# A change to a kernel

A Trainium2 kernel in raw Bass for eight cores. Each change is traced through the code before it is run; then its result is given, and at the end why.

## The inputs

The reference program's inputs, by name, type and shape, before any split over the cores:

~~~text
L0_attn_x: float32 [4, 4096, 1024]
L0_attn_Wd: float32 [1024, 1024]
L0_attn_bd: float32 [1024]
L0_attn_Wi: float32 [1024, 1024]
L0_attn_bi: float32 [1024]
L0_attn_gamma: float32 [1024]
L0_attn_beta: float32 [1024]
L0_ffn_router_w: float32 [1024, 8]
L0_ffn_w1: float32 [8, 1024, 4096]
L0_ffn_b1: float32 [8, 4096]
L0_ffn_w2: float32 [8, 4096, 1024]
L0_ffn_b2: float32 [8, 1024]
L0_ffn_gamma: float32 [8, 1024]
L0_ffn_beta: float32 [8, 1024]
~~~

## The kernel

This version passes the check below. Parts that the changes do not touch are left out, as marked.

~~~python
import numpy as np
from contextlib import ExitStack
import concourse.bass as bass
import concourse.mybir as mybir
from concourse.bass import IndirectOffsetOnAxis
from concourse.bass_utils import run_bass_kernel_spmd
F32 = mybir.dt.float32
BF16 = mybir.dt.bfloat16
I32 = mybir.dt.int32
U32 = mybir.dt.uint32
AF = mybir.ActivationFunctionType
ALU = mybir.AluOpType
AX = mybir.AxisListType
D = 1024
FC = 8
FF = 4096
E = 8
T_ALL = 4096
T_OWN = 2048
ST = 512
NT = T_ALL // ST
OWN0 = NT // 2
NU = T_ALL // 128
NV = T_OWN // 128
U0 = NU - NV
BLK = 256
NB = (2 * T_OWN + E * (BLK - 1)) // BLK
NCH = 16
CH = 2048
NCA = 12
# ... lines 31 to 42 left out
def constants():
# ... lines 44 to 51 left out
    c[:, C_TOK:C_P] = p + 128 * np.arange(NV)
    c[:, C_P:] = p
    return c
def build_nc():
    nc = bass.Bass("TRN2", target_bir_lowering=False)
    def din(name, shape):
        return nc.dram_tensor(name, shape, F32, kind="ExternalInput").ap()
# ... lines 59 to 64 left out
    abet = din("abet", [1, D])
    rw = din("rw", [128, FC * E])
    w1t = din("w1t", [E * NCH * 128, CH])
    w2t = din("w2t", [E * NCH * 128, CH])
# ... lines 69 to 72 left out
    ids = nc.dram_tensor("ids_scr", [E * T_OWN, 2], F32, kind="Internal").ap()
# ... lines 74 to 77 left out
    def sem(name):
        return stack.enter_context(nc.semaphore(name))
    def sems(name, n):
        return [sem(f"{name}{i}") for i in range(n)]
    def sb(name, shape, dt, scope=stack):
        return scope.enter_context(nc.sbuf_tensor(name, shape, dt))
    idb, cst, gbl, lrw = sem("idb"), sem("cst"), sem("gbl"), sem("lrw")
    wdi, w1p, w1q, w2p = sems("wdi", FC), sem("w1p"), sem("w1q"), sems("w2p", 4)
    xl, xp_ld, xo, xns = sems("xl", XB), sems("xp_ld", 4), sems("xo", 4), sems("xns", 3)
    idz, dmp, scat = sem("idz"), sem("dmp"), sem("scat")
    idl, xgl, b1l, rowl, yadd = sems("idl", 3), sems("xgl", 3), sems("b1l", 2), sem("rowl"), sem("yadd")
    w1l, w2l = sems("w1l", NCH), sems("w2l", NCH)
    xtt, dimm, stt_, rtt, rtr, rnk, cntm = (
        sem("xtt"), sem("dimm"), sem("stt_"), sem("rtt"), sem("rtr"), sem("rnk"), sem("cntm"))
    tT, w1m, w2m, w2h = sem("tT"), sem("w1m"), sem("w2m"), sem("w2h")
    xnd, xte, diev, xxd, xn2, rte, gsg, gel = (
        sem("xnd"), sem("xte"), sem("diev"), sem("xxd"), sem("xn2"), sem("rte"), sem("gsg"), sem("gel"))
    v_seq, v_init, sts, scn, mvs, ymid, mvm = (
        sem("v_seq"), sem("v_init"), sem("sts"), sem("scn"), sem("mvs"), sem("ymid"), sem("mvm"))
    lgv, dv, mvv, slv, cumv, tbx, tbw = (
        sem("lgv"), sem("dv"), sem("mvv"), sem("slv"), sem("cumv"), sem("tbx"), sem("tbw"))
    xTe, psv, yv = sem("xTe"), sem("psv"), sem("yv")
    bta, zer, p_seq, rsd, st2, idc = (
        sem("bta"), sem("zer"), sem("p_seq"), sem("rsd"), sem("st2"), sem("idc"))
    ident_f = sb("ident_f", [128, 128], F32)
    ident_b = sb("ident_b", [128, 128], BF16)
    lower_b = sb("lower_b", [128, 128], BF16)
    ones_b = sb("ones_b", [128, 128], BF16)
    cstf = sb("cstf", [128, C_N], F32)
    sel_c = sb("sel_c", [128, 1], F32)
    bd_c = sb("bd_c", [128, FC], F32)
    bi_c = sb("bi_c", [128, FC], F32)
    rw_b = sb("rw_b", [128, FC * E], BF16)
    cum = sb("cum", [128, E], BF16)
    cnt = sb("cnt", [128, E], F32)
# ... lines 113 to 116 left out
    rs1 = sb("rs1", [128, NU], F32)
    nm1 = sb("nm1", [128, NU], F32)
    rp1 = sb("rp1", [128, NV], F32)
    st2c = sb("st2c", [128, 2 * NV], F32)
    bst = sb("bst", [128, 12], F32)
    mv_s = [sb(f"mv_s{i}", [128, 2], F32) for i in range(2)]
    mv_m = [sb(f"mv_m{i}", [128, 2], F32) for i in range(2)]
    rss = [sb(f"rss{i}", [128, 1], F32) for i in range(2)]
# ... lines 125 to 128 left out
    lg = sb("lg", [128, E], F32)
    mx = sb("mx", [128, E], F32)
    ix = sb("ix", [128, E], U32)
    ixf = sb("ixf", [128, 2 * NV], F32)
    dgap = sb("dgap", [128, NV], F32)
    m12 = [sb(f"m12_{i}", [128, 2 * E], F32) for i in range(2)]
    mb = [sb(f"mb{i}", [128, E], BF16) for i in range(2)]
    rsel = sb("rsel", [128, 2 * E], F32)
    rsum = sb("rsum", [128, 2], F32)
    slot = sb("slot", [128, 2 * NV], I32)
    tg = sb("tg", [128, NV * 4], F32)
# ... lines 140 to 167 left out
    w1a = sb("w1a", [128, NCA * CH], BF16)
    pall = stack.enter_context(nc.psum_tensor("pall", [128, 4096], F32))
    def bank(i, n=1):
        return pall[:, i * 512:(i + n) * 512]
    ssm = ExitStack()
    wdi_b = sb("wdi_b", [128, 2 * FC * D], BF16, ssm)
# ... lines 174 to 176 left out
    dec = [sb(f"dec_{i}", [128, ST], F32, ssm) for i in range(2)]
    inj = [sb(f"inj_{i}", [128, ST], F32, ssm) for i in range(2)]
    states = [sb(f"states_{i}", [128, FC * ST], F32, ssm) for i in range(2)]
    xp = [sb(f"xp_{i}", [128, D], F32, ssm) for i in range(4)]
    xr = [sb(f"xr_{i}", [128, D], BF16, ssm) for i in range(3)]
    xn2T = [sb(f"xn2T_{i}", [128, D], BF16, ssm) for i in range(2)]
    gam_r = sb("gam_r", [128, D], F32, ssm)
    bet_r = sb("bet_r", [128, D], F32, ssm)
    ssm.close()
    ffn = ExitStack()
    w1b = sb("w1b", [128, (NCH - NCA) * CH], BF16, ffn)
    w2sb = sb("w2sb", [128, NCH * CH], BF16, ffn)
    hT = [sb(f"hT_{i}", [128, 32 * BLK], BF16, ffn) for i in range(2)]
    xrow = [[sb(f"xrow_{i}_{h}", [128, D], BF16, ffn) for h in range(2)] for i in range(3)]
    xT = sb("xT", [128, FC * BLK], BF16, ffn)
# ... lines 192 to 197 stand in the diff
        return idsb[:, (2 * j + h) * 2:(2 * j + h) * 2 + 2]
    with nc.Block() as block:
        @block.sync
        def _(y):
# ... lines 202 to 205 left out
            def load_xp(v):
                if v >= 4:
                    y.wait_ge(xo[v % 4], 16 * (v // 4))
                    y.wait_ge(xn2, v - 3)
                u = U0 + v
                y.dma_start(xp[v % 4][:], ssm_x[u * 128:(u + 1) * 128, :]).then_inc(xp_ld[v % 4], 16)
            def store_mid(v):
                y.wait_ge(ymid, v + 1)
                y.dma_start(out[v * 128:(v + 1) * 128, :], xp[v % 4][:]).then_inc(xo[v % 4], 16)
            def store_xn2(v):
                y.wait_ge(xn2, v + 1)
                y.dma_start(xn2d[v * 128:(v + 1) * 128, :], xr[v % 3][:]).then_inc(xns[v % 3], 16)
# ... lines 218 to 239 stand in the diff
            def then(ins):
                ins.then_inc(p_seq, 1)
                chain[0] += 1
                q.wait_ge(p_seq, chain[0])
            def root(of_mv, eps):
                then(q.tensor_scalar(p_h[:], of_mv[:, 1:2], eps, 0.5, ALU.add, ALU.mult))
                then(q.tensor_scalar(p_y[:].bitcast(I32), p_h[:].bitcast(I32), -0.5, SEED,
                                     ALU.mult, ALU.add))
                for i in range(3):
                    if i:
                        then(q.tensor_scalar(p_y[:], p_t[:], 1.5, p_y[:], ALU.subtract, ALU.mult))
                    then(q.tensor_scalar(p_t[:], p_y[:], p_h[:], p_y[:], ALU.mult, ALU.mult))
            def root_of_states(v):
                q.wait_ge(mvs, v + 1)
                root(mv_s[v % 2], EPS1)
                q.tensor_scalar(rss[v % 2][:], p_t[:], 1.5, p_y[:], ALU.subtract, ALU.mult
                                ).then_inc(rsd, 1)
                q.wait_ge(rsd, v + 1)
            def norm_of_xmid(v):
                to = st2c[:, 2 * v:2 * v + 2]
                q.wait_ge(mvm, v + 1)
                root(mv_m[v % 2], EPS1)
                then(q.tensor_scalar(to[:, 0:1], p_t[:], 1.5, p_y[:], ALU.subtract, ALU.mult))
                q.tensor_scalar(to[:, 1:2], mv_m[v % 2][:, 0:1], -1.0, to[:, 0:1],
# ... lines 264 to 277 stand in the diff
                    q.indirect_dma_start(
                        ids, IndirectOffsetOnAxis(slot[:, 2 * v + c:2 * v + c + 1], 0),
# ... lines 280 to 286 stand in the diff
            q.dma_start(lower_b[:], lower_dram).then_inc(lrw, 16)
# ... lines 288 to 315 stand in the diff
                    q.indirect_dma_start(id_of(j, h), None, ids,
                                         IndirectOffsetOnAxis(idxx[:, 2 * j + h:2 * j + h + 1], 0),
                                         bounds_check=slot_rows, oob_is_err=False).then_inc(idl[j % 3], 16)
            def tokens_of(j):
                q.wait_ge(idl[j % 3], 32 * (j // 3 + 1))
                q.tensor_copy(idxt[:, 2 * j:2 * j + 2],
                              idsb[:, 4 * j:4 * j + 4].rearrange("p (h w) -> p h w", h=2)[:, :, 1]
                              ).then_inc(idc, 1)
                q.wait_ge(idc, j + 1)
# ... lines 325 to 341 left out
            def add_out(j, halves):
                for h in halves:
                    at = 2 * j + h
                    then(q.tensor_scalar(idxo[:, at:at + 1], id_of(j, h)[:, 1:2], fil[:, at:at + 1],
                                         dump[:, at:at + 1], ALU.mult, ALU.add))
                for h in halves:
# ... lines 348 to 350 left out
                    q.indirect_dma_start(out, IndirectOffsetOnAxis(idxo[:, 2 * j + h:2 * j + h + 1], 0),
                                         tb[h][:], None, bounds_check=out_rows,
                                         compute_op=ALU.add).then_inc(yadd, 16)
            def gather_w(dst, table, signal, j, c):
                at = j * NCH + c
                q.indirect_dma_start(dst, None, table, IndirectOffsetOnAxis(idxw[:, at:at + 1], 0),
                                     bounds_check=w_rows, oob_is_err=False).then_inc(signal, 16)
            q.wait_ge(scat, 32 * NV)
            q.wait_ge(tbx, 1)
            gather_ids(0)
            gather_ids(1)
            for i in range(4):
                q.wait_ge(xo[i], 16 * (NV // 4))
            for i in range(3):
                q.wait_ge(xns[i], 16 * ((NV - i + 2) // 3))
            q.wait_ge(dmp, 32)
# ... lines 367 to 372 stand in the diff
                    gather_ids(i + 2)
                if i + 1 < NB:
                    tokens_of(i + 1)
# ... lines 376 to 386 left out
                if 1 <= i < NB:
                    for c in range(NCH):
                        q.wait_ge(w2m, NCH * (i - 1) + c + 1)
                        gather_w(w2sb[:, c * CH:(c + 1) * CH], w2t, w2l[c], i, c)
            q.wait_ge(yadd, 32 * NB)
        @block.tensor
        def _(t):
            def transpose_x(u):
# ... lines 395 to 400 stand in the diff
                                      xn[u % 2][:, kk * 128:(kk + 1) * 128], ident_b[:])
                ins.then_inc(xtt, 1)
            def products(k, m):
                if k == 0:
# ... lines 405 to 441 stand in the diff
                ins.then_inc(rtr, 1)
# ... lines 443 to 458 stand in the diff
                        t.wait_ge(xte, 4 * (k + 1))
                    products(k, 2 * s)
                if step == 20:
# ... lines 462 to 479 stand in the diff
            def transpose_block(j):
                t.wait_ge(xgl[j % 3], 32 * (j // 3 + 1))
                if j > 0:
                    t.wait_ge(xTe, j)
                to = bank(6, 2).bitcast(BF16)
                for kk in range(FC):
                    for h in range(2):
                        at = kk * BLK + h * 128
                        ins = t.transpose(to[:, at:at + 128],
                                          xrow[j % 3][h][:, kk * 128:(kk + 1) * 128], ident_b[:])
                ins.then_inc(tT, 1)
            def up(j):
                t.wait_ge(xTe, j + 1)
                for m in range(32):
# ... lines 494 to 504 left out
                    for kk in range(FC):
                        at = ((m % 2) * FC + kk) * 128
                        ins = t.matmul(pall[:, (m % 2) * 512:(m % 2) * 512 + BLK], w[:, at:at + 128],
                                       xT[:, kk * BLK:(kk + 1) * BLK],
                                       start=(kk == 0), stop=(kk == FC - 1))
                    ins.then_inc(w1m, 1)
            def down_half(j, kk, h):
                for dh in range(2):
                    at = kk * D + dh * 512
                    ins = t.matmul(bank(2 + 2 * h + dh),
                                   hT[j % 2][:, kk * BLK + h * 128:kk * BLK + (h + 1) * 128],
                                   w2sb[:, at:at + 512], start=(kk == 0), stop=(kk == 31))
                return ins
            def w2_there(j, c):
                if j > 0:
                    t.wait_ge(w2l[c], 16 * j)
                else:
                    t.wait_ge(w2p[c // 4], 16)
            def down(j):
# ... lines 524 to 526 left out
                for c in range(NCH):
                    w2_there(j, c)
                    for kk in (2 * c, 2 * c + 1):
                        for h in range(2):
                            ins = down_half(j, kk, h)
                    ins.then_inc(w2m, 1)
                    if c == 10 and j + 2 < NB:
                        transpose_block(j + 2)
            def last_down(j):
                t.wait_ge(gel, 32 * (j + 1))
                t.wait_ge(psv, 2 * j)
                for h in range(2):
                    for kk in range(32):
                        if h == 0 and kk % 2 == 0:
                            w2_there(j, kk // 2)
                        ins = down_half(j, kk, h)
                    ins.then_inc(w2h, 1)
# ... lines 544 to 551 left out
        def _(s):
            s.dma_start(bd_c[:], bd).then_inc(cst, 16)
            s.dma_start(bi_c[:], bi).then_inc(cst, 16)
# ... lines 555 to 557 left out
            s.dma_start(gam_r[:], agam[0].partition_broadcast(128)).then_inc(gbl, 16)
            s.dma_start(bet_r[:], abet[0].partition_broadcast(128)).then_inc(gbl, 16)
            def norm_x(u):
                s.wait_ge(sts, u // 4 + 1)
                if u >= 2:
                    s.wait_ge(xtt, u - 1)
                s.activation(xn[u % 2][:], x1[u % XB][:], AF.Identity, bias=nm1[:, u:u + 1],
                             scale=rs1[:, u:u + 1]).then_inc(xnd, 1)
            def keep_xT(u):
                k, sub = u // 4, u % 4
                s.wait_ge(xtt, u + 1)
                if k >= 2:
                    s.wait_ge(dimm, 16 * (k - 1))
                s.activation(
# ... lines 572 to 586 stand in the diff
                s.wait_ge(xp_ld[v % 4], 16 * (v // 4 + 1))
                s.activation(xp[v % 4][:], xp[v % 4][:], AF.Identity, bias=nm1[:, u:u + 1],
                             scale=rp1[:, v:v + 1]).then_inc(xxd, 1)
            def norm_xmid(v):
                s.wait_ge(st2, v + 1)
                if v >= 3:
                    s.wait_ge(xns[v % 3], 16 * (v // 3))
                    s.wait_ge(rtt, v - 2)
                s.activation(xr[v % 3][:], xp[v % 4][:], AF.Identity,
                             bias=st2c[:, 2 * v + 1:2 * v + 2], scale=st2c[:, 2 * v:2 * v + 1]
                             ).then_inc(xn2, 1)
            def keep_xn2T(v):
# ... lines 599 to 635 stand in the diff
                if i >= 2:
                    s.wait_ge(w2m, NCH * (i - 1))
                for m in range(32):
                    s.wait_ge(w1m, 32 * i + m + 1)
                    s.activation(hT[i % 2][:, m * BLK:(m + 1) * BLK],
                                 pall[:, (m % 2) * 512:(m % 2) * 512 + BLK], AF.Gelu,
                                 bias=b1c[i % 2][:, m:m + 1]).then_inc(gel, 1)
        @block.vector
        def _(v_):
            done = [None]
            count = {}
            def ends(ins, of=v_seq):
                count[of] = count.get(of, 0) + 1
                ins.then_inc(of, 1)
                done[0] = (of, count[of])
            def after():
                v_.wait_ge(*done[0])
            def moments(src, of_bst, to, signal=v_seq):
                after()
                ends(v_.bn_stats(of_bst[:, 0:6], src[:, 0:512]))
                ends(v_.bn_stats(of_bst[:, 6:12], src[:, 512:1024]))
                after()
                ends(v_.bn_aggr(to, of_bst[:]), signal)
            def moments_of_x(u):
                s = u % 4
                v_.wait_ge(xl[u % XB], 16 * (u // XB + 1))
                moments(x1[u % XB], bst, mv_x[:, 2 * s:2 * s + 2])
            def norms_of_x(g):
                m_ = mv_x[:].rearrange("p (s w) -> p s w", w=2)
                rs, nm = rs1[:, 4 * g:4 * g + 4], nm1[:, 4 * g:4 * g + 4]
                after()
                ends(v_.tensor_scalar(n_h[:], m_[:, :, 1], EPS1, 0.5, ALU.add, ALU.mult))
                after()
                ends(v_.tensor_scalar(n_y[:].bitcast(I32), n_h[:].bitcast(I32), -0.5, SEED,
                                      ALU.mult, ALU.add))
                for i in range(3):
                    after()
                    ends(v_.tensor_tensor(n_t[:], n_y[:], n_y[:], ALU.mult))
                    after()
                    ends(v_.tensor_tensor(n_t[:], n_t[:], n_h[:], ALU.mult))
                    after()
                    ends(v_.scalar_tensor_tensor(n_y[:] if i < 2 else rs, n_t[:], 1.5, n_y[:],
                                                 ALU.subtract, ALU.mult))
                after()
                if 4 * g >= U0:
                    ends(v_.tensor_scalar(rp1[:, 4 * g - U0:4 * g - U0 + 4], rs, 1.0, None, ALU.add))
                ends(v_.scalar_tensor_tensor(nm, m_[:, :, 0], -1.0, rs, ALU.mult, ALU.mult), sts)
            def scan(k, m):
                n = 8 * k + m
                if k == OWN0 and m == 0:
                    v_.wait_ge(cst, 80)
                    after()
                    ends(v_.tensor_scalar(carry[:], states[(k - 1) % 2][:, ST - 1::ST], sel_c[:, 0:1],
                                          None, ALU.mult))
# ... lines 690 to 692 left out
                v_.wait_ge(diev, 2 * n + 2)
# ... lines 694 to 697 left out
                else:
                    first = states[(k - 1) % 2][:, m * ST + ST - 1:m * ST + ST]
                ends(v_.tensor_tensor_scan(states[k % 2][:, m * ST:(m + 1) * ST], dec[n % 2][:],
# ... lines 701 to 716 stand in the diff
                moments(x, bst, mv_m[v % 2][:], mvm)
            def choose(v):
                m_ = m12[v % 2][:].rearrange("p (c e) -> p c e", c=2)
                two = ixf[:, 2 * v:2 * v + 2]
                v_.wait_ge(rtr, v + 1)
                ends(v_.tensor_copy(lg[:], pall[:, 4 * 512:4 * 512 + E]), lgv)
                after()
                ends(v_.max(mx[:], lg[:]))
                after()
                ends(v_.max_index(ix[:], mx[:], lg[:]))
                after()
                ends(v_.tensor_copy(two, ix[:, 0:2]))
                ends(v_.tensor_tensor(dgap[:, v:v + 1], mx[:, 0:1], mx[:, 1:2], ALU.subtract), dv)
                after()
                ends(v_.tensor_tensor(m_, cstf[:, C_IOTA:C_IOTA + E].unsqueeze(1).to_broadcast([128, 2, E]),
                                      two.unsqueeze(2).to_broadcast([128, 2, E]), ALU.is_equal))
                after()
                ends(v_.tensor_tensor(mb[v % 2][:], m_[:, 0], m_[:, 1], ALU.add), mvv)
            def place(v):
                m_ = m12[v % 2][:].rearrange("p (c e) -> p c e", c=2)
                r_ = rsel[:].rearrange("p (c e) -> p c e", c=2)
                v_.wait_ge(rnk, v + 1)
                ends(v_.tensor_tensor(cum[:], cum[:], mb[v % 2][:], ALU.add), cumv)
                ends(v_.tensor_tensor(
                    r_, pall[:, 4 * 512 + 64:4 * 512 + 64 + E].unsqueeze(1).to_broadcast([128, 2, E]), m_,
                    ALU.mult))
                after()
                ends(v_.tensor_reduce(rsum[:], r_, AX.X, ALU.add))
                after()
                ends(v_.scalar_tensor_tensor(slot[:, 2 * v:2 * v + 2], ixf[:, 2 * v:2 * v + 2],
                                             float(T_OWN), rsum[:], ALU.mult, ALU.add), slv)
            v_.memset(ones_b[:], 1.0)
            v_.memset(ones8[:], 1.0)
            ends(v_.memset(cum[:], 0.0), v_init)
            for u in range(4):
                moments_of_x(u)
            norms_of_x(0)
# ... lines 754 to 785 stand in the diff
                return a.rearrange("p (j e) -> p j e", e=E)
            scr = hT[1][:].bitcast(F32)
            le, oh, tj = (scr[:, i * NB * E:(i + 1) * NB * E] for i in range(3))
            cmpe = scr[:, 3 * NB * E:3 * NB * E + 56]
            v_.wait_ge(cntm, 1)
            after()
            ends(v_.tensor_copy(cnt[:], pall[:, 4 * 512 + 128:4 * 512 + 128 + E]))
            after()
            ends(v_.tensor_tensor(cmpe.rearrange("p (e i) -> p e i", e=E),
                                  cnt[:].unsqueeze(2).to_broadcast([128, E, 7]),
                                  cstf[:, C_THR:C_JJ].rearrange("p (e i) -> p e i", e=E), ALU.is_gt))
            after()
            ends(v_.tensor_reduce(nbe[:], cmpe.rearrange("p (e i) -> p e i", e=E), AX.X, ALU.add))
            after()
            ends(v_.tensor_scalar(nbe[:], nbe[:], 1.0, None, ALU.add))
            after()
            ends(v_.tensor_tensor_scan(inc_[:], ones8[:], nbe[:], 0.0, ALU.mult, ALU.add))
# ... lines 803 to 808 left out
            ends(v_.tensor_reduce(ej[:], grid(le), AX.X, ALU.add))
            ends(v_.tensor_tensor(grid(tj), grid(le), by_block(nbe[:]), ALU.mult))
# ... lines 811 to 813 left out
            ends(v_.tensor_reduce(exj[:], grid(tj), AX.X, ALU.add))
            after()
            ends(v_.tensor_tensor(grid(tj), grid(oh), by_block(cnt[:]), ALU.mult))
            ends(v_.scalar_tensor_tensor(r0[:], exj[:], -float(BLK), cstf[:, C_JV:C_HP], ALU.mult, ALU.add))
            after()
            ends(v_.tensor_reduce(nj[:], grid(tj), AX.X, ALU.add))
            ends(v_.scalar_tensor_tensor(row0[:], ej[:], float(T_OWN), r0[:], ALU.mult, ALU.add))
            after()
            ends(v_.tensor_tensor(rem[:], nj[:], r0[:], ALU.subtract))
            hp = cstf[:, C_HP:C_WC].unsqueeze(1).to_broadcast([128, NB, 2])
            def halves(a):
                return a[:].rearrange("p (j h) -> p j h", h=2)
            def per_half(a):
                return a[:].unsqueeze(2).to_broadcast([128, NB, 2])
            ends(v_.tensor_tensor(halves(idxf), per_half(row0), hp, ALU.add))
            after()
            ends(v_.tensor_tensor(halves(inv), hp, per_half(rem), ALU.is_ge))
            ends(v_.tensor_scalar(idxb1[:], ej[:], 128.0, cstf[:, C_P:C_N], ALU.mult, ALU.add))
            after()
            ends(v_.scalar_tensor_tensor(idxx[:], inv[:], float(BIG), idxf[:], ALU.mult, ALU.add), tbx)
# ... lines 834 to 836 left out
            ends(v_.tensor_scalar(chg[:, 1:NB], chg[:, 1:NB], -float(BIG), float(BIG), ALU.mult, ALU.add))
# ... lines 838 to 844 left out
            ends(v_.tensor_tensor(
                idxw[:].rearrange("p (j c) -> p j c", c=NCH)[:, 1:NB],
                wbase[:, 1:NB].unsqueeze(2).to_broadcast([128, NB - 1, NCH]),
                cstf[:, C_WC:C_TOK].unsqueeze(1).to_broadcast([128, NB - 1, NCH]), ALU.add), tbw)
            def keep_block(j):
# ... lines 850 to 852 left out
                ends(v_.tensor_copy(xT[:], bank(6, 2).bitcast(BF16)), xTe)
            def residual(j, h):
                after()
                ends(v_.tensor_tensor(tb[h][:], bank(2 + 2 * h, 2), rowc[:, 0:D], ALU.add))
                after()
                ends(v_.tensor_tensor(tb[h][:], tb[h][:], xrow[j % 3][h][:], ALU.add), psv)
            def normalise(j, h):
                y = rs2[:]
                moments(tb[h], bst2, mv2[:])
                after()
                ends(v_.tensor_scalar(v_h[:], mv2[:, 1:2], EPS2, 0.5, ALU.add, ALU.mult))
                ends(v_.scalar_tensor_tensor(tb[h][:], tb[h][:], mv2[:, 0:1], rowc[:, D:2 * D],
                                             ALU.subtract, ALU.mult))
                after()
                ends(v_.tensor_scalar(y.bitcast(I32), v_h[:].bitcast(I32), -0.5, SEED, ALU.mult, ALU.add))
                for _ in range(3):
                    after()
                    ends(v_.scalar_tensor_tensor(v_t[:], y, v_h[:], y, ALU.mult, ALU.mult))
                    after()
                    ends(v_.scalar_tensor_tensor(y, v_t[:], 1.5, y, ALU.subtract, ALU.mult))
                after()
                ends(v_.scalar_tensor_tensor(tb[h][:], tb[h][:], y, rowc[:, 2 * D:3 * D], ALU.mult, ALU.add))
                after()
                ends(v_.tensor_scalar(tb[h][:], tb[h][:], id_of(j, h)[:, 0:1], None, ALU.mult), yv)
            def finish(j):
                v_.wait_ge(w2m, NCH * (j + 1))
                v_.wait_ge(rowl, 16 * (j + 1))
                if j > 0:
                    v_.wait_ge(yadd, 32 * j)
                for h in range(2):
                    residual(j, h)
                for h in range(2):
                    normalise(j, h)
# ... lines 886 to 894 stand in the diff
                v_.wait_ge(w2h, h + 1)
                residual(NB - 1, h)
# ... lines 897 to 903 left out
def kernel(L0_attn_x, L0_attn_Wd, L0_attn_bd, L0_attn_Wi, L0_attn_bi,
# ... lines 905 to 915 left out
    common = {
# ... lines 917 to 920 left out
        "abet": np.ascontiguousarray(f32(L0_attn_beta).reshape(1, D)),
        "rw": np.ascontiguousarray(
            f32(L0_ffn_router_w).reshape(FC, 128, E).transpose(1, 0, 2)).reshape(128, FC * E),
        "w1t": np.ascontiguousarray(w1).reshape(E * NCH * 128, CH),
        "w2t": np.ascontiguousarray(w2).reshape(E * NCH * 128, CH),
# ... lines 926 to 945 left out
~~~

## The check

Each version is built for the chip and then run in the instruction-level simulator with its race detector on. The run must end, and the outputs must be finite and agree with the reference within bounds. A version can fail by a data race, a semaphore race, a deadlock, NaN or inf, wrong values, a read of memory that it has not written, or a refusal by the build. The simulator fills memory that was never written with NaN and refuses most reads of bytes that still belong to an earlier tile.

## Change 1, to the kernel above

~~~diff
--- before.py
+++ after.py
@@ -192,6 +192,9 @@
     b1c = [sb(f"b1c_{i}", [128, 32], F32, ffn) for i in range(2)]
     tb = [sb(f"tb_{h}", [128, D], F32, ffn) for h in range(2)]
     rowc = sb("rowc", [128, 3 * D], F32, ffn)
+    def tokens_psum(v):
+        b = pall[:].rearrange("p (b f) -> p b f", f=512)
+        return b[:, 5:7] if v % 2 == 0 else b[:, 3:8:4]
     def w1_chunk(c):
         return w1a[:, c * CH:(c + 1) * CH] if c < NCA else w1b[:, (c - NCA) * CH:(c - NCA + 1) * CH]
     def id_of(j, h):
@@ -218,22 +221,22 @@
             for u in range(6):
                 load_x(u)
             y.wait_ge(zer, 1)
-            y.dma_start(ids.rearrange("(p a) w -> p a w", p=128),
-                        tg[:, 0:2].unsqueeze(1).to_broadcast([128, 128, 2])).then_inc(idz, 16)
+            y.dma_start(ids.rearrange("(p a) w -> p (a w)", p=128), w1a[:, 0:512].bitcast(F32)
+                        ).then_inc(idz, 16)
             y.wait_ge(gbl, 32)
             for h in range(2):
                 y.dma_start(out[T_OWN + h * 128:T_OWN + (h + 1) * 128, :], bet_r[:]).then_inc(dmp, 16)
             for u in range(6, 10):
                 load_x(u)
-            for t in range(NU + 6):
+            for t in range(NU + 7):
                 if t + 10 < NU:
                     load_x(t + 10)
-                if 0 <= t - 21 < NV:
-                    store_mid(t - 21)
-                if 0 <= t - 17 < NV:
-                    load_xp(t - 17)
                 if 0 <= t - 22 < NV:
-                    store_xn2(t - 22)
+                    store_mid(t - 22)
+                if 0 <= t - 19 < NV:
+                    load_xp(t - 19)
+                if 0 <= t - 23 < NV:
+                    store_xn2(t - 23)
         @block.gpsimd
         def _(q):
             chain = [0]
@@ -264,14 +267,13 @@
                                 ALU.mult, ALU.mult).then_inc(st2, 1)
             def add_beta(v):
                 q.wait_ge(xxd, v + 1)
-                q.tensor_tensor(xp[v % 4][:], xp[v % 4][:], bet_r[:], ALU.add).then_inc(bta, 1)
+                q.dma_start(xp[v % 4][:], abet[0].partition_broadcast(128), accum_op=ALU.add
+                            ).then_inc(bta, 16)
             slot_rows, own_rows, b1_rows = (
                 q.to_reg(E * T_OWN - 1), q.to_reg(T_OWN - 1), q.to_reg(E * 128 - 1))
             w_rows, row_rows, out_rows = (
                 q.to_reg(E * NCH * 128 - 1), q.to_reg(E - 1), q.to_reg(T_OWN + BLK - 1))
             def scatter_ids(v):
-                if v == 0:
-                    q.wait_ge(idz, 16)
                 q.wait_ge(slv, v + 1)
                 q.wait_ge(gsg, v + 1)
                 for c in range(2):
@@ -280,7 +282,7 @@
                         tg[:, 4 * v + 2 * c:4 * v + 2 * c + 2], None, bounds_check=slot_rows,
                         oob_is_err=False).then_inc(scat, 16)
             q.dma_start(ident_b[:], ident_dram).then_inc(idb, 16)
-            q.memset(tg[:], 0.0).then_inc(zer, 1)
+            q.memset(w1a[:, 0:512], 0.0).then_inc(zer, 1)
             for m in range(FC):
                 q.dma_start(wdi_b[:, m * 2048:(m + 1) * 2048], WdWi[m * 128:(m + 1) * 128, :]
                             ).then_inc(wdi[m], 16)
@@ -288,28 +290,31 @@
             q.dma_start(rw_b[:], rw).then_inc(lrw, 16)
             q.memset(idsb[:], 0.0).then_inc(zer, 1)
             q.wait_ge(gbl, 32)
-            for t in range(NU + 8):
+            def first_w2(i):
+                q.dma_start(w2sb[:, i * 4 * CH:(i + 1) * 4 * CH].rearrange("p (c f) -> p c f", c=4),
+                            w2t[i * 512:(i + 1) * 512, :].rearrange("(c p) f -> p c f", p=128)
+                            ).then_inc(w2p[i], 16)
+            for t in range(NU + 10):
                 if 2 <= t < 2 + NCA:
                     c = t - 2
+                    if c == 0:
+                        q.wait_ge(idz, 16)
                     q.dma_start(w1_chunk(c), w1t[c * 128:(c + 1) * 128, :]).then_inc(w1p, 16)
+                if 0 <= t - 21 < NV:
+                    root_of_states(t - 21)
+                if 0 <= t - 22 < NV:
+                    norm_of_xmid(t - 22)
                 if 0 <= t - 20 < NV:
-                    root_of_states(t - 20)
-                if 0 <= t - 19 < NV:
-                    add_beta(t - 19)
-                if 0 <= t - 23 < NV:
-                    scatter_ids(t - 23)
+                    add_beta(t - 20)
+                if 0 <= t - 26 < NV:
+                    scatter_ids(t - 26)
                 if t == NU:
                     q.wait_ge(dimm, 16 * NT)
                     q.dma_start(w1b[:].rearrange("p (c f) -> p c f", c=NCH - NCA),
                                 w1t[NCA * 128:NCH * 128, :].rearrange("(c p) f -> p c f", p=128)
                                 ).then_inc(w1q, 16)
-                    for i in range(4):
-                        q.dma_start(
-                            w2sb[:, i * 4 * CH:(i + 1) * 4 * CH].rearrange("p (c f) -> p c f", c=4),
-                            w2t[i * 512:(i + 1) * 512, :].rearrange("(c p) f -> p c f", p=128)
-                        ).then_inc(w2p[i], 16)
-                if 0 <= t - 20 < NV:
-                    norm_of_xmid(t - 20)
+                if t in (NU + 2, NU + 4):
+                    first_w2((t - NU) // 2 - 1)
             q.wait_ge(zer, 2)
             def gather_ids(j):
                 for h in range(2):
@@ -367,6 +372,8 @@
             tokens_of(0)
             gather_x(0)
             gather_b1(0)
+            first_w2(2)
+            first_w2(3)
             q.wait_ge(tbw, 1)
             for i in range(NB + 2):
                 if i + 2 < NB:
@@ -395,6 +402,8 @@
                 t.wait_ge(xnd, u + 1)
                 if u > 0:
                     t.wait_ge(xte, u)
+                if u >= 28:
+                    t.wait_ge(rte, u - 27)
                 to = bank(0).bitcast(BF16)
                 for kk in range(FC):
                     ins = t.transpose(to[:, kk * 128:(kk + 1) * 128],
@@ -405,37 +414,37 @@
                     t.wait_ge(wdi[m], 16)
                 for which in range(2):
                     i = 16 * k + 2 * m + which
-                    if i >= 3:
-                        t.wait_ge(diev, i - 2)
+                    if i >= 2:
+                        t.wait_ge(diev, i - 1)
                     for kk in range(FC):
                         at = ((m * 2 + which) * FC + kk) * 128
-                        ins = t.matmul(bank(1 + i % 3), wdi_b[:, at:at + 128],
+                        ins = t.matmul(bank(1 + i % 2), wdi_b[:, at:at + 128],
                                        xnT[k % 2][:, kk * ST:(kk + 1) * ST],
                                        start=(kk == 0), stop=(kk == FC - 1))
                     ins.then_inc(dimm, 1)
             def transpose_states(v):
                 k, s = OWN0 + v // 4, v % 4
                 t.wait_ge(scn, 8 * (k + 1))
-                if v > 0:
-                    t.wait_ge(ymid, v)
+                if v >= 2:
+                    t.wait_ge(ymid, v - 1)
+                to = tokens_psum(v)
                 for m in range(FC):
                     at = m * ST + s * 128
-                    ins = t.transpose(pall[:, 5 * 512 + m * 128:5 * 512 + (m + 1) * 128],
+                    ins = t.transpose(to[:, m // 4, m % 4 * 128:(m % 4 + 1) * 128],
                                       states[k % 2][:, at:at + 128], ident_f[:])
                 ins.then_inc(stt_, 1)
             def transpose_xn2(v):
                 t.wait_ge(xn2, v + 1)
+                t.wait_ge(xte, min(v + 28, NU))
                 if v > 0:
                     t.wait_ge(rte, v)
-                to = bank(7).bitcast(BF16)
+                to = bank(0).bitcast(BF16)
                 for kk in range(FC):
                     ins = t.transpose(to[:, kk * 128:(kk + 1) * 128],
                                       xr[v % 3][:, kk * 128:(kk + 1) * 128], ident_b[:])
                 ins.then_inc(rtt, 1)
             def route(v):
                 t.wait_ge(rte, v + 1)
-                if v > 0:
-                    t.wait_ge(slv, v)
                 for kk in range(FC):
                     ins = t.matmul(pall[:, 4 * 512:4 * 512 + E], xn2T[v % 2][:, kk * 128:(kk + 1) * 128],
                                    rw_b[:, kk * E:(kk + 1) * E], start=(kk == 0), stop=(kk == FC - 1))
@@ -443,16 +452,16 @@
             def rank(v):
                 t.wait_ge(mvv, v + 1)
                 if v > 0:
-                    t.wait_ge(cumv, v)
+                    t.wait_ge(slv, v)
                 to = pall[:, 4 * 512 + 64:4 * 512 + 64 + E]
                 ins = t.matmul(to, lower_b[:], mb[v % 2][:], start=True, stop=(v == 0))
                 if v > 0:
                     ins = t.matmul(to, ones_b[:], cum[:], start=False, stop=True)
                 ins.then_inc(rnk, 1)
             t.wait_ge(idb, 16)
-            for u in range(4):
+            for u in range(5):
                 transpose_x(u)
-            for step in range(NU + 8):
+            for step in range(NU + 9):
                 k, s = step // 4, step % 4
                 if step < NU:
                     if s == 0:
@@ -462,18 +471,18 @@
                     t.wait_ge(cst, 80)
                     t.wait_ge(lrw, 32)
                     t.wait_ge(v_init, 1)
+                if 0 <= step - 25 < NV:
+                    rank(step - 25)
+                if 0 <= step - 24 < NV:
+                    route(step - 24)
                 if 0 <= step - 23 < NV:
-                    rank(step - 23)
-                if step + 4 < NU:
-                    transpose_x(step + 4)
+                    transpose_xn2(step - 23)
+                if step < NU:
+                    products(k, 2 * s + 1)
+                if step + 5 < NU:
+                    transpose_x(step + 5)
                 if 0 <= step - 20 < NV:
                     transpose_states(step - 20)
-                if 0 <= step - 21 < NV:
-                    transpose_xn2(step - 21)
-                if step < NU:
-                    products(k, 2 * s + 1)
-                if 0 <= step - 22 < NV:
-                    route(step - 22)
             t.wait_ge(slv, NV)
             t.matmul(pall[:, 4 * 512 + 128:4 * 512 + 128 + E], ones_b[:], cum[:],
                      start=True, stop=True).then_inc(cntm, 1)
@@ -572,15 +581,17 @@
                     xnT[k % 2][:].rearrange("p (kk t) -> p kk t", kk=FC)[:, :, sub * 128:(sub + 1) * 128],
                     bank(0).bitcast(BF16).rearrange("p (kk t) -> p kk t", kk=FC), AF.Copy
                 ).then_inc(xte, 1)
-            def gate_and_input(k, m):
+            def gate(k, m):
                 n = 8 * k + m
                 s.wait_ge(dimm, 2 * n + 1)
                 if n >= 2:
                     s.wait_ge(scn, n - 1)
-                s.activation(dec[n % 2][:], bank(1 + (2 * n) % 3), AF.Sigmoid, bias=bd_c[:, m:m + 1]
+                s.activation(dec[n % 2][:], bank(1), AF.Sigmoid, bias=bd_c[:, m:m + 1]
                              ).then_inc(diev, 1)
+            def injected(k, m):
+                n = 8 * k + m
                 s.wait_ge(dimm, 2 * n + 2)
-                s.activation(inj[n % 2][:], bank(1 + (2 * n + 1) % 3), AF.Identity, bias=bi_c[:, m:m + 1]
+                s.activation(inj[n % 2][:], bank(2), AF.Identity, bias=bi_c[:, m:m + 1]
                              ).then_inc(diev, 1)
             def skip_x(v):
                 u = U0 + v
@@ -599,37 +610,40 @@
                 s.wait_ge(rtt, v + 1)
                 if v >= 2:
                     s.wait_ge(rtr, v - 1)
-                s.activation(xn2T[v % 2][:], bank(7).bitcast(BF16), AF.Copy).then_inc(rte, 1)
+                s.activation(xn2T[v % 2][:], bank(0).bitcast(BF16), AF.Copy).then_inc(rte, 1)
             def gates(v):
                 s.wait_ge(dv, v + 1)
                 s.activation(tg[:, 4 * v:4 * v + 1], dgap[:, v:v + 1], AF.Sigmoid)
                 s.activation(tg[:, 4 * v + 2:4 * v + 3], dgap[:, v:v + 1], AF.Sigmoid, scale=-1.0
                              ).then_inc(gsg, 1)
-            for u in range(4):
+            for u in range(5):
                 norm_x(u)
                 if u > 0:
                     keep_xT(u - 1)
-            keep_xT(3)
             s.wait_ge(cst, 80)
             s.wait_ge(v_init, 2)
-            for step in range(NU + 8):
+            for step in range(NU + 9):
                 k, sub = step // 4, step % 4
                 if step + 4 < NU:
-                    norm_x(step + 4)
+                    keep_xT(step + 4)
+                if step + 5 < NU:
+                    norm_x(step + 5)
                 if step < NU:
-                    gate_and_input(k, 2 * sub)
-                if 0 <= step - 21 < NV:
-                    norm_xmid(step - 21)
-                if step + 4 < NU:
-                    keep_xT(step + 4)
+                    gate(k, 2 * sub)
+                if 0 <= step - 20 < NV:
+                    skip_x(step - 20)
+                if step < NU:
+                    injected(k, 2 * sub)
                 if 0 <= step - 23 < NV:
-                    gates(step - 23)
+                    keep_xn2T(step - 23)
                 if step < NU:
-                    gate_and_input(k, 2 * sub + 1)
-                if 0 <= step - 21 < NV:
-                    keep_xn2T(step - 21)
-                if 0 <= step - 18 < NV:
-                    skip_x(step - 18)
+                    gate(k, 2 * sub + 1)
+                if 0 <= step - 25 < NV:
+                    gates(step - 25)
+                if step < NU:
+                    injected(k, 2 * sub + 1)
+                if 0 <= step - 22 < NV:
+                    norm_xmid(step - 22)
             s.wait_ge(tbx, 1)
             for i in range(NB):
                 s.wait_ge(b1l[i % 2], 16 * (i // 2 + 1))
@@ -701,16 +715,24 @@
                                            inj[n % 2][:], first, ALU.mult, ALU.add), scn)
             def moments_of_states(v):
                 v_.wait_ge(stt_, v + 1)
-                moments(bank(5, 2), bst, mv_s[v % 2][:], mvs)
+                src = tokens_psum(v)
+                after()
+                ends(v_.bn_stats(bst[:, 0:6], src[:, 0]))
+                ends(v_.bn_stats(bst[:, 6:12], src[:, 1]))
+                after()
+                ends(v_.bn_aggr(mv_s[v % 2][:], bst[:]), mvs)
             def mid(v):
                 x = xp[v % 4]
-                after()
-                ends(v_.scalar_tensor_tensor(bank(5, 2), bank(5, 2), mv_s[v % 2][:, 0:1], gam_r[:],
+                st = tokens_psum(v)
+                def pair(a):
+                    return a[:].rearrange("p (b f) -> p b f", b=2)
+                after()
+                ends(v_.scalar_tensor_tensor(st, st, mv_s[v % 2][:, 0:1], pair(gam_r),
                                              ALU.subtract, ALU.mult))
-                v_.wait_ge(bta, v + 1)
+                v_.wait_ge(bta, 16 * (v + 1))
                 v_.wait_ge(rsd, v + 1)
                 after()
-                ends(v_.scalar_tensor_tensor(x[:], bank(5, 2), rss[v % 2][:], x[:], ALU.mult, ALU.add),
+                ends(v_.scalar_tensor_tensor(pair(x), st, rss[v % 2][:], pair(x), ALU.mult, ALU.add),
                      ymid)
                 if v >= 2:
                     v_.wait_ge(st2, v - 1)
@@ -754,32 +776,31 @@
             for u in range(4, 8):
                 moments_of_x(u)
             norms_of_x(1)
+            moments_of_x(8)
             v_.wait_ge(cst, 80)
-            v_.wait_ge(zer, 1)
-            v_.wait_ge(idz, 16)
             ends(v_.tensor_copy(
                 tg[:].rearrange("p (v c w) -> p v c w", c=2, w=2)[:, :, :, 1],
                 cstf[:, C_TOK:C_TOK + NV].unsqueeze(2).to_broadcast([128, NV, 2])), v_init)
-            for step in range(NU + 8):
+            for step in range(NU + 10):
                 k, s = step // 4, step % 4
+                if 0 <= step - 21 < NV:
+                    moments_of_states(step - 21)
                 if step < NU:
                     scan(k, 2 * s)
-                if step + 8 < NU:
-                    moments_of_x(step + 8)
-                if 0 <= step - 20 < NV:
-                    moments_of_states(step - 20)
+                if step + 9 < NU:
+                    moments_of_x(step + 9)
+                if 0 <= step - 24 < NV:
+                    choose(step - 24)
+                if 0 <= step - 25 < NV:
+                    place(step - 25)
                 if step < NU:
                     scan(k, 2 * s + 1)
-                if 0 <= step - 23 < NV:
-                    place(step - 23)
-                if 0 <= step - 22 < NV:
-                    choose(step - 22)
-                if 0 <= step - 20 < NV:
-                    if step == 20:
+                if 0 <= step - 21 < NV:
+                    if step == 21:
                         v_.wait_ge(gbl, 32)
-                    mid(step - 20)
-                if s == 3 and step + 8 < NU:
-                    norms_of_x((step + 8) // 4)
+                    mid(step - 21)
+                if s == 2 and step + 9 < NU:
+                    norms_of_x((step + 9) // 4)
             def by_block(a):
                 return a.unsqueeze(1).to_broadcast([128, NB, E])
             def grid(a):
@@ -886,9 +907,9 @@
             keep_block(0)
             keep_block(1)
             for i in range(2, NB + 1):
-                finish(i - 2)
                 if i < NB:
                     keep_block(i)
+                finish(i - 2)
             v_.wait_ge(rowl, 16 * NB)
             v_.wait_ge(yadd, 32 * (NB - 1))
             for h in range(2):
~~~

### Trace

1. The hunks, in order.
 - `tokens_psum(v)`: banks 5,6 for even v; 3,7 for odd v.
 - Sync: zero source of `ids` becomes `w1a[:, 0:512]` viewed as F32. Stores and `load_xp` move later.
 - Pool: `add_beta` becomes an accumulating DMA with `bta` += 16. The `idz` wait moves before w1 chunk 0, the loop is reordered, and the w2 loads are split.
 - Tensor: bank 0 is shared by `transpose_x` and `transpose_xn2`. Products use banks 1,2. `route` loses its `slv` wait and `rank` waits `slv`. Steps shift.
 - Scalar: `gate` and `injected` are split and reordered.
 - Vector: state moments and `mid` use two-bank views, steps shift, and `keep_block(i)` precedes `finish(i-2)`.

2. Zero source. 512 bf16 are 256 F32, and `ids` is 128 partitions of 128*2 = 256, so the shapes agree. The memset increments `zer`, sync waits `zer` 1, and the DMA increments `idz`. Pool waits `idz` 16 before `w1_chunk(0)` overwrites those bytes, and every scatter follows that wait. `tg` loses its memset: gates write columns 4v and 4v+2, and the token copy writes every w=1 column. `scatter_ids` reads only those, after `gsg`. Closed.

3. Products. Output i goes to bank 1 + i%2 after `diev` >= i-1, so evacuation i-2 is done. `gate` reads bank 1 (even i) and `injected` reads bank 2 (odd i), in that order. Closed.

4. Bank 0. `transpose_xn2(v)` at step v+23 waits `xte` min(v+28, 32). At step 23 that is 28, and `keep_xT(27)` stands at the head of scalar step 23. `transpose_x(28)`, later in the same PE step, waits `rte` 1, which is `keep_xn2T(0)`. For v=15 `xte` is 32 and `rte` is 15. Writers and readers alternate.

5. Bank 4 without the `slv` wait in `route`. Could `route(n-24)` write while `place(n-25)` reads? PE step n issues `rank(n-25)`, then `route(n-24)`. Vector step n runs `choose(n-24)` first, which waits `rtr` n-23, the completion of that route, and only then `place(n-25)`. The next `rank(n-24)` waits `mvv` n-23 and `slv` n-24, so both readers have ended. At step 24 only route 0 exists; at step 40 only rank 15. The count matmul waits `slv` NV. `m12` and `mb` have two copies, and `choose(v+2)` follows `place(v)`. Ordered.

6. State banks. `transpose_states(v)` waits `ymid` v-1, which is `mid(v-2)`, the last user of the same pair. Products no longer use bank 3, and xn2 has left bank 7. The views are [128,2,512], the same element count as `pair(gam_r)` and `pair(x)`, with one PSUM tensor input each. The states buffer: `moments_of_states(3)` waits `stt_` 4 at the head of vector step 24, before the scan for k=6. Closed.

7. Deadlock inside a step. Scalar n: `keep_xT(n+4)` needs `xtt` n+5 from PE step n-1. `gate` needs `dimm` 4n+1. `keep_xn2T(n-23)` needs `rtt` from PE step n before its second product, whose `diev` 4n+2 the earlier `injected` supplies. `norm_xmid(n-22)` needs `st2`, from Pool iteration n, which needs `mvm` from vector n-1. PE's `rank` needs vector n-1. `norm_x(4g)` at scalar step 4g-5 needs `norms_of_x(g)`, done at vector step 4g-6. `moments_of_x(n+9)` needs the load at sync n-1. `load_xp(v)` at t=v+19 waits for `store_mid(v-4)`, issued at t=v+18, and `xn2` from scalar step v+18. No cycle appears in the printed lines.

8. Loop ends. Sync reaches t=38 (`store_xn2(15)`), PE 40 (`rank(15)`), scalar 40 (`gates(15)`), vector 41 (`place(15)` at 40), Pool 41 (`scatter_ids(15)`). All sixteen tiles are served.

9. w2 loads. Parts 0 and 1 go out at t=34 and 36, after the `dimm` 16*NT wait of t=32; parts 2 and 3 go later still. Each has its own `w2p`. Every part is later than in the passing version, behind the same wait. For `keep_block` before `finish`, `keep_block(2)` needs `transpose_block(2)`, issued inside `down(0)`. The deciding Pool lines 376 to 386 are left out.

10. `add_beta`. The engine permits it: the Trainium skill ties accumulation during a DMA to GpSimd. `xxd` v+1 orders it after `skip_x(v)`, and source and destination are both F32. Its completion is `.then_inc(bta, 16)` on one semaphore for all v, and its consumer is `v_.wait_ge(bta, 16 * (v + 1))` in `mid(v)`. Can `add_beta(v+1)` be in flight before `add_beta(v)` has landed?

11. By hand, v=0. Pool t=20 issues `add_beta(0)`. Pool t=21 runs `root_of_states(0)`, which waits `mvs` 1 and its own `rsd` 1; `norm_of_xmid(-1)` is absent. Then `add_beta(1)` waits `xxd` 2, from `skip_x(1)` in scalar step 21, which needs `xp_ld[1]`. None of those waits on `bta`: `mvs` 1 comes from `moments_of_states(0)` at the head of vector step 21, while `mid(0)` with its `bta` 16 wait stands at the end of that step. So `add_beta(1)` may be issued while `add_beta(0)` is in flight.

12. Middle trip, v=7. At t=28 Pool runs `root_of_states(7)`, `norm_of_xmid(6)`, `add_beta(8)`. `norm_of_xmid(6)` needs `mid(6)`, which waited `bta` 112, so `add_beta(6)` is behind it by count; `add_beta(7)`, from t=27, has nobody waiting for it yet. The waits in `load_xp(8)` are for tile 4. `mid(7)` waits `bta` 128, and increments of DMA 8 can contribute to that. At the end, `add_beta(15)` can overlap `add_beta(14)` while `mid(14)` waits 240. Only `mid(15)` at 256 needs every increment.

13. Does one issuing queue rescue this? The Trainium skill's DMA page says DMAs through one engine or queue are not ordered in completion, that each DMA issued from GpSimd posts sixteen separate +1s, and that two DMAs in flight on one semaphore can satisfy a wait before the earlier has landed. The neighbouring loads and stores keep per-slot semaphores (`xp_ld` 4, `xl`, `xo`, `xns`); `bta` is a single one, which sufficed when a Pool instruction incremented it by 1. The suspicion stands: DMA v+1 can meet the wait meant for DMA v, and `mid(v)` could then read and write `xp[v % 4]` while the accumulate is still landing there.

14. Weighing. PSUM sharing, zeroing, loop ends and the printed dependency order close. The remaining fault is the intermediate `bta` wait, which increments of two unordered DMAs can meet, first at `mid(0)`. A data race on `xp` would be its consequence, so the semaphore finding ranks first. The forecast is a semaphore race; the doubt is whether the detector treats one Pool queue as finishing in order.

Verdict before the run: it fails with a semaphore race (chance of passing: 27 in 100).

### Result

The version failed with a semaphore race.

~~~text
SemaphoreRace: DVE (I-18274) waits for semaphore $216 bta >= 16, which can be met by Pool (I-255) (incremented it to 16) and also by Pool (I-274) (incremented it to 32): on hardware the wait may pass after either.
~~~

## Trying a fix

Steps 10 to 13 found this fault. DVE (I-18274) is the wait of `mid(0)` for `bta >= 16`; Pool (I-255) and Pool (I-274) fit `add_beta(0)` and `add_beta(1)`. Alternating semaphores suffice: `add_beta(v + 2)` follows `norm_of_xmid(v)`, whose `mvm` wait follows the `bta` wait in `mid(v)`.

~~~diff
--- before.py
+++ after.py
@@ -99,5 +99,5 @@
     xTe, psv, yv = sem("xTe"), sem("psv"), sem("yv")
     bta, zer, p_seq, rsd, st2, idc = (
-        sem("bta"), sem("zer"), sem("p_seq"), sem("rsd"), sem("st2"), sem("idc"))
+        sems("bta", 2), sem("zer"), sem("p_seq"), sem("rsd"), sem("st2"), sem("idc"))
     ident_f = sb("ident_f", [128, 128], F32)
     ident_b = sb("ident_b", [128, 128], BF16)
@@ -269,5 +269,5 @@
                 q.wait_ge(xxd, v + 1)
                 q.dma_start(xp[v % 4][:], abet[0].partition_broadcast(128), accum_op=ALU.add
-                            ).then_inc(bta, 16)
+                            ).then_inc(bta[v % 2], 16)
             slot_rows, own_rows, b1_rows = (
                 q.to_reg(E * T_OWN - 1), q.to_reg(T_OWN - 1), q.to_reg(E * 128 - 1))
@@ -730,5 +730,5 @@
                 ends(v_.scalar_tensor_tensor(st, st, mv_s[v % 2][:, 0:1], pair(gam_r),
                                              ALU.subtract, ALU.mult))
-                v_.wait_ge(bta, 16 * (v + 1))
+                v_.wait_ge(bta[v % 2], 16 * (v // 2 + 1))
                 v_.wait_ge(rsd, v + 1)
                 after()
~~~

Each `bta[v % 2]` gains 16 for every second tile, so the wait of `mid(v)` counts exactly the accumulates of its parity up to v. The next one on that semaphore is issued only after `mid(v)` has passed its wait. One more semaphore is taken, and `bta` was number 216 of 256 possible. The remaining doubt is a second fault behind the first, in the left-out lines or in the new order of `keep_block` and `finish`. Chance of passing: 79 in 100.

The patched version passed the check.

The run confirms that two alternating semaphores remove the reported race and that no second fault shows in this check; the patched version was not run on a chip. The patch cures the fault: `add_beta(v + 1)` may still overlap `add_beta(v)`, and no part of the change is given up. The forecast's "number 216 of 256 possible" misreads the message: `$216` names the semaphore and is not a count of those taken.

## Why change 1 failed

The rule that decides the case is on the Trainium skill's DMA page: a DMA's increment of 16 arrives as separate +1s, and two DMAs in flight on one semaphore can fill a wait before the earlier has landed. Before the change, `add_beta` was a Pool `tensor_tensor` with one +1 at its completion, in a queue that is first in, first out, so a cumulative count named the tile that had finished.

A chip would be exposed: `mid` could read and write `xp` while the accumulate is still landing. No run on a chip is shown.

The trace in hindsight. The forecast was right, by the right cause. Steps 10 to 13 decided it, and their recounts hold. The result settles the doubt in step 14 about a Pool queue finishing in order: the checker does not assume it for these DMAs. Step 9 rested partly on left-out Pool lines and step 7 on printed lines only. The patched version keeps the lines that steps 2 to 9 examine and passes with all of them together, so no fault that the check would report is left in them; no hunk was tested alone.

To carry over. When a compute instruction that increments a semaphore by 1 becomes a DMA incrementing it by 16, check whether the next DMA on that semaphore is ordered after the consumer's wait on the previous one, or after the previous one's full increment. If it is ordered after neither, a cumulative count meant for the previous one alone does not show which has landed.
